# A change to a kernel

A Trainium2 kernel in Tile for eight cores. Each change is traced through the code before it is run; then its result is given, and at the end why.

## The reference

~~~python
import numpy as np
import jax
import jax.numpy as jnp
def _softmax(x, axis=-1):
    return jax.nn.softmax(x, axis=axis)
def _gelu(x):
    return jax.nn.gelu(x, approximate=True)
def _silu(x):
    return jax.nn.silu(x)
def _sigmoid(x):
    return jax.nn.sigmoid(x)
def _layernorm(x, axis=-1, eps=1e-05):
    m = jnp.mean(x, axis=axis, keepdims=True)
    v = jnp.var(x, axis=axis, keepdims=True)
    return (x - m) / jnp.sqrt(v + eps)
def _scatter_add(tgt, idx, src, axis=0):
    return tgt.at[idx].add(src)
def _segment_sum(src, seg, n):
    return jax.ops.segment_sum(src, seg, n)
kernel_name = 'mk_adaln_d1_jaxref_r8_c0910b'
def setup_float32(seed: int=0):
    np.random.seed(seed)
    _w = jnp.asarray
    def _L0_attn_setup():
        import jax, jax.numpy as jnp
        import numpy as np
        NUM_HEADS = 16
        BASE = 10000.0
        def _rope(t, cos_t, sin_t):
            k_max = t.shape[-1] // 2
            tr = t.reshape(*t.shape[:-1], k_max, 2)
            x0, x1 = (tr[..., 0], tr[..., 1])
            out = jnp.stack([cos_t * x0 - sin_t * x1, sin_t * x0 + cos_t * x1], axis=-1)
            return out.reshape(t.shape)
        key = jax.random.key(0)
        ks = jax.random.split(key, 5)
        b, n, c = (4, 512, 128)
        return {'x': jax.random.normal(ks[0], (b, n, c), jnp.float32), 'W_qk': jax.random.normal(ks[1], (2 * c, c), jnp.float32) * 0.02, 'b_qk': jax.random.normal(ks[2], (2 * c,), jnp.float32) * 0.02, 'lepe_w': jax.random.normal(ks[3], (c, 1, 3), jnp.float32) * 0.1, 'lepe_b': jax.random.normal(ks[4], (c,), jnp.float32) * 0.02}
    _L0_attn_in = _L0_attn_setup()
    def _L0_ffn_setup():
        import jax, jax.numpy as jnp
        import numpy as np
        B, N, DIM = (2, 256, 128)
        HEADS, DIM_HEAD, EXPERTS = (8, 64, 8)
        SCALE = DIM_HEAD ** (-0.5)
        key = jax.random.key(0)
        ks = jax.random.split(key, 6)
        dim_inner = HEADS * DIM_HEAD
        return {'x': jax.random.normal(ks[0], (B, N, DIM), jnp.float32), 'w_q': jax.random.normal(ks[1], (DIM, dim_inner), jnp.float32) * 0.02, 'w_k': jax.random.normal(ks[2], (DIM, dim_inner), jnp.float32) * 0.02, 'w_gate': jax.random.normal(ks[3], (DIM, HEADS * EXPERTS), jnp.float32) * 0.02, 'value_experts': jax.random.normal(ks[4], (EXPERTS, HEADS, DIM, DIM_HEAD), jnp.float32) * 0.02, 'output_experts': jax.random.normal(ks[5], (EXPERTS, HEADS, DIM_HEAD, DIM), jnp.float32) * 0.02}
    _L0_ffn_in = _L0_ffn_setup()
    _L0_c = _w((lambda *s: np.random.randn(*s).astype(np.float32) * 0.05)(4, 128))
    _L0_wmod = _w((lambda *s: np.random.randn(*s).astype(np.float32) * 0.05)(128, 6 * 128) * 128 ** (-0.5))
    _d = {'L0_attn_x': _L0_attn_in['x'], 'L0_attn_W_qk': _L0_attn_in['W_qk'], 'L0_attn_b_qk': _L0_attn_in['b_qk'], 'L0_attn_lepe_w': _L0_attn_in['lepe_w'], 'L0_attn_lepe_b': _L0_attn_in['lepe_b'], 'L0_ffn_w_q': _L0_ffn_in['w_q'], 'L0_ffn_w_k': _L0_ffn_in['w_k'], 'L0_ffn_w_gate': _L0_ffn_in['w_gate'], 'L0_ffn_value_experts': _L0_ffn_in['value_experts'], 'L0_ffn_output_experts': _L0_ffn_in['output_experts'], 'L0_c': _L0_c, 'L0_wmod': _L0_wmod}
    _x0 = _d['L0_attn_x']
    _d['L0_attn_x'] = jax.random.normal(jax.random.fold_in(jax.random.key(0), 1), (4, 1024, 128), dtype=_x0.dtype)
    del _x0
    return _d
def reference_float32(L0_attn_x, L0_attn_W_qk, L0_attn_b_qk, L0_attn_lepe_w, L0_attn_lepe_b, L0_ffn_w_q, L0_ffn_w_k, L0_ffn_w_gate, L0_ffn_value_experts, L0_ffn_output_experts, L0_c, L0_wmod):
    def _L0_attn_ref(x, W_qk, b_qk, lepe_w, lepe_b):
        import jax, jax.numpy as jnp
        import numpy as np
        NUM_HEADS = 16
        BASE = 10000.0
        def _rope(t, cos_t, sin_t):
            k_max = t.shape[-1] // 2
            tr = t.reshape(*t.shape[:-1], k_max, 2)
            x0, x1 = (tr[..., 0], tr[..., 1])
            out = jnp.stack([cos_t * x0 - sin_t * x1, sin_t * x0 + cos_t * x1], axis=-1)
            return out.reshape(t.shape)
        b, n, c = x.shape
        h = NUM_HEADS
        d = c // h
        k_max = c // 2
        theta = 1.0 / BASE ** (jnp.arange(k_max, dtype=jnp.float32) / k_max)
        cos_t, sin_t = (jnp.cos(theta), jnp.sin(theta))
        qk = x @ W_qk.T + b_qk
        q = jax.nn.elu(qk[..., :c]) + 1.0
        k = jax.nn.elu(qk[..., c:]) + 1.0
        q_rope = _rope(q, cos_t, sin_t).reshape(b, n, h, d).transpose(0, 2, 1, 3)
        k_rope = _rope(k, cos_t, sin_t).reshape(b, n, h, d).transpose(0, 2, 1, 3)
        qh = q.reshape(b, n, h, d).transpose(0, 2, 1, 3)
        kh = k.reshape(b, n, h, d).transpose(0, 2, 1, 3)
        vh = x.reshape(b, n, h, d).transpose(0, 2, 1, 3)
        z = 1.0 / (jnp.einsum('bhnd,bhd->bhn', qh, kh.mean(axis=2)) + 1e-06)
        kv = jnp.einsum('bhnd,bhne->bhde', k_rope, vh) * (1.0 / n)
        attn = jnp.einsum('bhnd,bhde->bhne', q_rope, kv) * z[..., None]
        out = attn.transpose(0, 2, 1, 3).reshape(b, n, c)
        v_cn = x.transpose(0, 2, 1)
        pe = jax.lax.conv_general_dilated(v_cn, lepe_w, window_strides=(1,), padding=((1, 1),), feature_group_count=c, dimension_numbers=('NCH', 'OIH', 'NCH'))
        pe = pe + lepe_b[None, :, None]
        return out + pe.transpose(0, 2, 1)
    def _L0_ffn_ref(x, w_q, w_k, w_gate, value_experts, output_experts):
        import jax, jax.numpy as jnp
        import numpy as np
        B, N, DIM = (2, 256, 128)
        HEADS, DIM_HEAD, EXPERTS = (8, 64, 8)
        SCALE = DIM_HEAD ** (-0.5)
        b, n, _ = x.shape
        q = (x @ w_q).reshape(b, n, HEADS, DIM_HEAD).transpose(0, 2, 1, 3)
        k = (x @ w_k).reshape(b, n, HEADS, DIM_HEAD).transpose(0, 2, 1, 3)
        gates = jax.nn.sigmoid((x @ w_gate).reshape(b, n, HEADS, EXPERTS).transpose(0, 2, 1, 3))
        sel = jnp.argmax(gates, axis=-1)
        gm = jax.nn.one_hot(sel, EXPERTS, dtype=x.dtype) * gates
        values = jnp.einsum('bhne,ehdk,bnd->bhnk', gm, value_experts, x)
        sim = jnp.einsum('bhid,bhjd->bhij', q * SCALE, k)
        causal_mask = jnp.triu(jnp.ones((n, n), dtype=bool), 1)
        sim = jnp.where(causal_mask, jnp.finfo(sim.dtype).min, sim)
        attn = jax.nn.softmax(sim, axis=-1)
        out = jnp.einsum('bhij,bhjk->bhik', attn, values)
        out = jnp.einsum('bhne,ehkd,bhnk->bhnd', gm, output_experts, out)
        return out.sum(axis=1)
    x = L0_attn_x
    mod = (_silu(L0_c) @ L0_wmod).reshape(L0_c.shape[0], 6, 1, -1)
    sa, ca, ga, sb, cb, gb = (mod[:, 0], mod[:, 1], mod[:, 2], mod[:, 3], mod[:, 4], mod[:, 5])
    ga = (2 * (ga >= 0) - 1) * jnp.maximum(jnp.abs(ga), 0.25)
    gb = (2 * (gb >= 0) - 1) * jnp.maximum(jnp.abs(gb), 0.25)
    h = _layernorm(x, axis=-1) * (1 + ca) + sa
    x = x + ga * _L0_attn_ref(h, L0_attn_W_qk, L0_attn_b_qk, L0_attn_lepe_w, L0_attn_lepe_b)
    h = _layernorm(x, axis=-1) * (1 + cb) + sb
    x = x + gb * _L0_ffn_ref(h, L0_ffn_w_q, L0_ffn_w_k, L0_ffn_w_gate, L0_ffn_value_experts, L0_ffn_output_experts)
    return x
_drawn_inputs = setup_float32
def setup_float32(seed=0):
    import zlib
    import numpy as np
    out = dict(_drawn_inputs(seed))
    spreads = {}
    factors = {'L0_attn_W_qk': 8.0,
     'L0_attn_b_qk': 24.395,
     'L0_attn_lepe_b': 8.0,
     'L0_ffn_w_q': 8.0,
     'L0_ffn_w_k': 8.0,
     'L0_ffn_w_gate': 8.0,
     'L0_ffn_value_experts': 8.0,
     'L0_ffn_output_experts': 8.0}
    for name, (base, spread) in spreads.items():
        noise = np.random.default_rng([zlib.crc32(name.encode()), seed]).standard_normal(out[name].shape)
        drawn = base * np.exp(spread * noise) if base else spread * noise
        out[name] = jnp.asarray(drawn.astype(out[name].dtype))
    for name, factor in factors.items():
        out[name] = (out[name] * factor).astype(out[name].dtype)
    return out
def setup_inputs():
    return {k: jnp.asarray(v).astype(jnp.bfloat16) for k, v in setup_float32(0).items()}
def reference(**inputs):
    out = reference_float32(**{k: v.astype(jnp.float32) for k, v in inputs.items()})
    return jax.tree.map(lambda v: v.astype(jnp.bfloat16), out)
~~~

## The kernel

This version passes the check below. Parts that the changes do not touch are left out, as marked.

~~~python
from concourse import bass, mybir
from concourse.libnrt import (
    PhysicalAddress,
    get_dma_mask_from_physical,
    logical_to_physical_core_id,
)
AF = mybir.ActivationFunctionType
OP = mybir.AluOpType
AX = mybir.AxisListType
ET = mybir.EngineType
F32 = mybir.dt.float32
BF = mybir.dt.bfloat16
P = 128
T = 1024
NT = 8
NH = 4
BIG = 1.0e30
def input_shard_spec():
    return {
        "L0_attn_x": (("core_a", "core_b"), None, None),
        "L0_c": (("core_a", "core_b"), None),
        "L0_ffn_w_q": (None, "hbm"),
        "L0_ffn_w_k": (None, "hbm"),
        "L0_ffn_w_gate": (None, "hbm"),
        "L0_ffn_value_experts": (None, "hbm", None, None),
        "L0_ffn_output_experts": (None, "hbm", None, None),
    }
class Slot:
    def __init__(self, pool, tag, bufs, shape, dt, name):
        self.pool, self.tag, self.bufs = pool, tag, bufs
        self.shape, self.dt, self.name = shape, dt, name
        self.tile = None
    def __getitem__(self, idx):
        if self.tile is None:
            self.tile = self.pool.tile(self.shape, self.dt, name=self.name, tag=self.tag, bufs=self.bufs)
        return self.tile[idx]
class Op:
    __slots__ = ("fresh", "xfer", "gap", "e", "cost", "fn", "lat", "slots", "preds", "succs", "prio", "end", "n", "kind", "bias")
class Plan:
    LAT = {"PE": 0.17, "ACT": 0.12, "DVE": 0.12, "POOL": 0.12, "SP": 0.1}
    SELF = {"PE": 0.0, "ACT": 0.06, "DVE": 0.06, "POOL": 0.06, "SP": 0.0}
    def __init__(self):
        self.ops, self.writer, self.readers = [], {}, {}
        self.bias = 0.0
    def add(self, e, cost, fn, r=(), w=(), lat=0.0, kind=None, xfer=0.0):
        o = Op()
        o.xfer, o.gap, o.fresh = xfer, 0.0, []
# ... lines 48 to 64 left out
        for k in w:
            self.writer[k] = [o]
            self.readers[k] = []
        o.preds.pop(o, None)
        for p in o.preds:
            p.succs.append(o)
        self.ops.append(o)
        return o
    def order(self):
# ... lines 74 to 86 left out
        while ready:
            best, cands = None, []
            for o in ready:
                t = max(
                    [p.end + p.lat + (self.SELF if p.e == o.e else self.LAT)[p.e] for p in o.preds], default=0.0
                )
                ok, need = True, {}
                for s in o.slots:
                    if s not in owned:
                        fl = tags.setdefault(s.tag, [0.0] * s.bufs)
                        need[s.tag] = need.get(s.tag, 0) + 1
                        if len(fl) < need[s.tag]:
                            ok = False
                            break
                        t = max(t, sorted(fl)[need[s.tag] - 1] + 0.12)
                if not ok:
                    continue
                es = ("PE", "ACT", "DVE", "POOL") if o.kind == "all" else (o.e,)
# ... lines 105 to 140 left out
def ca(n, ptr=0):
    return 0.06 + 0.000833 * n + 0.09 * ptr
def cv(n, x=1, ps=False):
    return (0.125 if ps else 0.065) + n * 0.00104 / x
def cg(n):
    return 0.07 + 0.00195 * n
def cm(n, k=1):
    return k * max(0.04, n * 0.00055)
def kernel(tc, ins, outs):
    nc = tc.nc
    out = outs[0]
    V, A, G, TE = nc.vector, nc.scalar, nc.gpsimd, nc.tensor
# ... lines 153 to 160 left out
    ):
        def S(shape, dt, name):
            return cst.tile(shape, dt, name=name)
        def PS(tag, shape, dt, name):
            return Slot(ps, tag, {"s": 2, "v": 2, "o": 1}[tag], shape, dt, name)
        def W(shape, dt, name, tag=None, bufs=2):
            return Slot(wk, tag or name, bufs, shape, dt, name)
        def load(e, tile, src, key, xfer=0.1):
            eng = nc.sync if e == "SP" else nc.scalar
            op(e, 0.6, lambda: eng.dma_start(out=tile, in_=src), w=[key], lat=2.0, xfer=xfer)
        x_sb = S([P, NT, P], BF, "x_sb")
        xr = x_d[0].rearrange("(t p) c -> p t c", p=P)
        load("SP", x_sb[:, 0:4], xr[:, 0:4], "x0", 0.7)
        load("SP", x_sb[:, 4:8], xr[:, 4:8], "x1", 0.7)
        c_sb = S([P, 1], BF, "c_sb")
        load("ACT", c_sb[:], ins["L0_c"].rearrange("o c -> c o"), "c")
        wmod = S([P, 768], BF, "wmod")
        load("ACT", wmod[:], ins["L0_wmod"][:, :], "wmod", 0.6)
        wqk = S([P, 2, P], BF, "wqk")
        load("SP", wqk[:], ins["L0_attn_W_qk"].rearrange("(a p) c -> p a c", p=P), "wqk")
        bk_row = S([1, P], BF, "bk_row")
        load("SP", bk_row[:], ins["L0_attn_b_qk"][P : 2 * P].unsqueeze(0), "bk")
        bq = S([P, 1], BF, "bq")
        load("SP", bq[:], ins["L0_attn_b_qk"][0:P].unsqueeze(1), "bq")
        lw = S([P, 3], BF, "lw")
        load("SP", lw[:], ins["L0_attn_lepe_w"].rearrange("c o k -> c (o k)"), "lw")
        lb_row = S([1, P], BF, "lb_row")
        load("SP", lb_row[:], ins["L0_attn_lepe_b"][:].unsqueeze(0), "lb")
        wg = S([P, 32], BF, "wg")
        load("SP", wg[:], ins["L0_ffn_w_gate"][:, :], "wg")
        wq = S([P, 256], BF, "wq")
        load("SP", wq[:], ins["L0_ffn_w_q"][:, :], "wq")
        wkk = S([P, 256], BF, "wkk")
        load("SP", wkk[:], ins["L0_ffn_w_k"][:, :], "wkk")
        ve = S([P, 8, NH, 64], BF, "ve")
        load("SP", ve[:], ins["L0_ffn_value_experts"].rearrange("e h c k -> c e h k"), "ve", 2.9)
        oe0 = W([P, 8, 2, P], BF, "oe0", "om")
        for pr in range(2):
            op("SP", 0.6, lambda pr=pr: nc.sync.dma_start(
                out=oe0[:, :, pr, :],
                in_=ins["L0_ffn_output_experts"][:, 2 * pr : 2 * pr + 2].rearrange("e h k c -> (h k) e c")),
# ... lines 202 to 218 left out
        def mk_m16():
            G.memset(m16[:], 1.0)
            G.affine_select(out=m16[:], in_=m16[:], compare_op=OP.is_ge, fill=0.0, base=0,
                            pattern=[[-8, 16]], channel_multiplier=1)
            G.affine_select(out=m16[:], in_=m16[:], compare_op=OP.is_ge, fill=0.0, base=7,
                            pattern=[[8, 16]], channel_multiplier=-1)
        op("POOL", 0.4, mk_m16, w=["m16"])
        rowi = S([P, 8], F32, "rowi")
        def mk_rowi():
            for e in range(8):
                V.memset(rowi[:, e : e + 1], float(8 - e))
        op("DVE", 0.4, mk_rowi, w=["rowi"])
        ones2 = S([P, 2], BF, "ones2")
        def mk_ones2():
            V.memset(ones2[:], 0.0)
            V.memset(ones2[0:64, 0:1], 1.0)
            V.memset(ones2[64:128, 1:2], 1.0)
# ... lines 236 to 242 left out
        def ln_stats(src, tiles, mv, rs, nm, rkey):
            t0, n = tiles[0], len(tiles)
            st = W([P, n, 6], F32, f"st{n}")
            for i, t in enumerate(tiles):
                op("DVE", 0.2, lambda i=i, t=t: V.bn_stats(st[:, i, :], src(t)), r=[rkey(t)], w=[(st, i)])
            for i, t in enumerate(tiles):
                op("DVE", 0.075, lambda i=i, t=t: V.bn_aggr(mv[:, t, :], st[:, i, :]), r=[(st, i)], w=[(nm + "mv", t)])
            s = slice(t0, t0 + n)
            op("DVE", 0.07, lambda: V.tensor_scalar(rs[:, s], mv[:, s, 1], 1e-5, None, OP.add),
               r=[(nm + "mv", t) for t in tiles], w=[(nm + "rs", t0)])
            op("POOL", 0.35 + 0.16 * n, lambda: G.tensor_tensor(rs[:, s], rs[:, s], nhalf[:, s], OP.pow),
               r=[(nm + "rs", t0), "nhalf"], w=[(nm + "rs", t) for t in tiles])
# ... lines 255 to 261 left out
        op("DVE", 0.07, lambda: V.tensor_scalar(sg[:], th[:], 0.5, 0.5, OP.mult, OP.add), r=["th"], w=["sg"])
        scf = S([P, 1], F32, "scf")
        op("DVE", 0.07, lambda: V.tensor_tensor(scf[:], sg[:], c_sb[:], OP.mult), r=["sg", "c"], w=["scf"])
        sc = S([P, 2], BF, "sc")
        op("DVE", 0.07, lambda: V.tensor_copy(sc[:, 0:1], scf[:]), r=["scf"], w=["sc0"])
        op("DVE", 0.07, lambda: V.tensor_tensor(sc[:, 1:2], scf[:], sc[:, 0:1], OP.subtract), r=["scf", "sc0"], w=["sc1"])
        colp = PS("o", [P, 512], F32, "colp")
        def mm_col():
            for j in range(6):
                for i in range(2):
                    TE.matmul(colp[:, j : j + 1], lhsT=wmod[:, j * P : (j + 1) * P], rhs=sc[:, i : i + 1],
                              start=(i == 0), stop=(i == 1))
        op("PE", 0.5, mm_col, r=["wmod", "sc0", "sc1"], w=[colp])
        mcol = S([P, 6], F32, "mcol")
        op("DVE", 0.1, lambda: V.tensor_copy(mcol[:], colp[:, 0:6]), r=[colp], w=["mcol"])
        mc1 = S([P, 2], F32, "mc1")
        op("DVE", 0.07, lambda: V.tensor_scalar(mc1[:], mcol[:, 1:5:3], 1.0, None, OP.add), r=["mcol"], w=["mc1"])
        scb = S([P, 2, P], BF, "scb")
        op("DVE", 0.2, lambda: V.tensor_copy(scb[:], sc[:].unsqueeze(2).to_broadcast([P, 2, P])), r=["sc0", "sc1"], w=["scb"])
        rowp = PS("s", [P, 1024], F32, "rowp")
        def mm_row(c0, c1):
            for i in range(2):
                TE.matmul(rowp[:, c0:c1], lhsT=scb[:, i, :], rhs=wmod[:, c0:c1], start=(i == 0), stop=(i == 1))
# ... lines 285 to 289 left out
        def mk_bq():
            V.tensor_copy(bqf[:, 0:1], bq[:])
            V.tensor_scalar(bqf[:, 1:2], bq[:], 1.0, None, OP.add)
        op("DVE", 0.14, mk_bq, r=["bq"], w=["bqf"])
        wT = S([P, 2, P], BF, "wT")
        wps = PS("o", [P, 1024], BF, "wps")
        def tr_w():
            for a in range(2):
                TE.transpose(wps[:, a * P : (a + 1) * P], wqk[:, a, :], ident[:])
        op("PE", 0.22, tr_w, r=["wqk", "ident"], w=[wps])
        op("DVE", 0.2, lambda: V.tensor_copy(wT[:], wps[:, 0:256].rearrange("p (a c) -> p a c", a=2)), r=[wps], w=["wT"])
# ... lines 301 to 305 left out
                op("DVE", 0.22, lambda t=t: V.tensor_scalar(xh1[:, t, 0:P], x_sb[:, t, :], mv1[:, t, 0:1], rs1[:, t : t + 1],
                                                            OP.subtract, OP.mult),
                   r=[("amv", t), ("ars", t), f"x{hf}"], w=[("xh1", t)])
# ... lines 309 to 317 left out
                op("DVE", 0.7, lambda hs=hs, xtp=xtp: V.tensor_scalar(hT[:, hs], xtp[:, 0:512], mc1[:, 0:1], mcol[:, 0:1], OP.mult, OP.add),
                   r=hk, w=[("hT", hf)])
# ... lines 320 to 322 left out
        for hf in range(2):
# ... lines 324 to 327 left out
            def mm_k(hf=hf, kps=kps):
                for i in range(4):
                    t = 4 * hf + i
                    TE.matmul(kps[:, i, :], lhsT=hT[:, 1 + t * P : 1 + (t + 1) * P], rhs=wT[:, 1, :], start=False, stop=(i == 3))
            op("PE", 0.43, mm_k, r=[("hT", hf), "wT", kps], w=[kps])
            ke = W([P, 4, P], BF, "ke", "ex")
            op("ACT", 0.48, lambda ke=ke, kps=kps: A.activation(ke[:], kps[:], AF.Exp), r=[kps], w=[ke])
            op("DVE", 0.2, lambda ke=ke: V.tensor_scalar(ke[:], ke[:], 1.0, None, OP.min), r=[ke], w=[ke])
            op("DVE", 0.6, lambda s=s, ke=ke, kps=kps: V.scalar_tensor_tensor(kx[:, s, :], kps[:], 1.0, ke[:], OP.add, OP.max),
               r=[ke, kps], w=[("kx", hf)])
            def mm_kv(hf=hf):
                for t in range(4 * hf, 4 * hf + 4):
                    TE.matmul(kvp[:, 0:129], lhsT=kx[:, t, :], rhs=xh1[:, t, 0:129], start=(t == 0), stop=(t == NT - 1))
# ... lines 341 to 344 left out
        def graw():
            return rowp[:, 0:768].rearrange("p (j c) -> p j c", c=P)[:, 2:6:3, :]
        op("DVE", 0.33, lambda: V.tensor_scalar(g2[:], graw(), 0.0, 2.0, OP.is_ge, OP.mult), r=[(rowp, 0), (rowp, 1)], w=["g2"])
        op("DVE", 0.34, lambda: V.scalar_tensor_tensor(g1[:], g2[:], 1.0, graw(), OP.subtract, OP.mult),
           r=["g2", (rowp, 0), (rowp, 1)], w=["g1"])
        op("DVE", 0.2, lambda: V.tensor_scalar(g1[:], g1[:], 0.25, None, OP.max), r=["g1"], w=["g1"])
        op("DVE", 0.34, lambda: V.scalar_tensor_tensor(gab[:], g2[:], 1.0, g1[:], OP.subtract, OP.mult), r=["g1", "g2"], w=["gab"])
        ga_b, gb_b = gab[:, 0, :], gab[:, 1, :]
        gam = S([P, P], F32, "gam")
        op("DVE", 0.2, lambda: V.tensor_tensor(gam[:].rearrange("p (h e) -> p h e", e=8), ga_b.rearrange("p (h e) -> p h e", e=8),
                                               m16[:].unsqueeze(2).to_broadcast([P, 16, 8]), OP.mult), r=["gab", "m16"], w=["gam"])
        acoef = S([P, P], F32, "acoef")
        op("DVE", 0.2, lambda: V.scalar_tensor_tensor(acoef[:], rowp[:, P : 2 * P], 1.0, gam[:], OP.add, OP.mult),
           r=["gam", (rowp, 0)], w=["acoef"])
        bcoef = S([P, P], F32, "bcoef")
        op("DVE", 0.2, lambda: V.tensor_tensor(bcoef[:], rowp[:, 0:P], gam[:], OP.mult), r=["gam", (rowp, 0)], w=["bcoef"])
        dg = S([P, 3, P], BF, "dg")
        for j in range(3):
            op("DVE", 0.26, lambda j=j: V.scalar_tensor_tensor(dg[:, j, :], ident[:], lw[:, j : j + 1], ga_b, OP.mult, OP.mult),
               r=["ident", "lw", "gab"], w=[("dg", j)])
        lbg = S([1, P], BF, "lbg")
        op("DVE", 0.14, lambda: V.tensor_tensor(lbg[:], lb_row[:], gab[0:1, 0, :], OP.mult), r=["lb", "gab"], w=["lbg"])
        for hf in range(2):
# ... lines 368 to 372 left out
            op("ACT", 0.57, lambda qe=qe, qps=qps: A.activation(qe[:], qps[:], AF.Exp, bias=bqf[:, 0:1]), r=[qps, "bqf"], w=[qe])
            op("DVE", 0.2, lambda qe=qe: V.tensor_scalar(qe[:], qe[:], 1.0, None, OP.min), r=[qe], w=[qe])
            op("DVE", 0.66, lambda c=c, qe=qe, qps=qps: V.scalar_tensor_tensor(qx[:, c], qps[:], bqf[:, 1:2], qe[:], OP.add, OP.max),
               r=[qe, qps, "bqf"], w=[("qx", hf)])
        ksum = S([P, 1], F32, "ksum")
        op("DVE", 0.07, lambda: V.tensor_copy(ksum[:], kvp[:, P : P + 1]), r=[kvp], w=["ksum"])
        kvt = S([P, P], F32, "kvt")
        op("DVE", 0.2, lambda: V.tensor_tensor(kvt[:], kvp[:, 0:P], acoef[:], OP.mult), r=[kvp, "acoef"], w=["kvt"])
        kvb = S([P, P + 16], BF, "kvb")
        op("DVE", 0.2, lambda: V.tensor_scalar(kvb[:, P : P + 16], m16[:], ksum[:], None, OP.mult), r=["m16", "ksum"], w=["kvb1"])
        op("DVE", 0.2, lambda: V.scalar_tensor_tensor(kvb[:, 0:P], bcoef[:], ksum[:], kvt[:], OP.mult, OP.add),
           r=["bcoef", "ksum", "kvt"], w=["kvb0"])
        ident_f = S([P, P], F32, "ident_f")
        op("DVE", 0.14, lambda: V.tensor_copy(ident_f[:], ident[:]), r=["ident"], w=["ident_f"])
        half_i = S([P, P], BF, "half_i")
        op("DVE", 0.1, lambda: V.tensor_scalar(half_i[:], ident[:], 0.5, None, OP.mult), r=["ident"], w=["half_i"])
        wg_f = S([P, 32], BF, "wg_f")
        op("DVE", 0.1, lambda: V.tensor_copy(wg_f[:].rearrange("p (b a e) -> p a b e", a=2, b=2),
                                             wg[:].rearrange("p (a b e) -> p a b e", a=2, b=2)), r=["wg"], w=["wg_f"])
        gbq = S([P, P], BF, "gbq")
        op("DVE", 0.1, lambda: V.tensor_scalar(gbq[:], gb_b, 0.25, None, OP.mult), r=["gab"], w=["gbq"])
        vd = S([P, 3, 2, NH, 64], BF, "vd")
        for a in range(3):
# ... lines 396 to 399 left out
        for e in range(8):
            op("POOL", 0.6, lambda e=e: G.tensor_tensor(oe[:, e], oe0[:, e], gbq[:].unsqueeze(1).to_broadcast([P, 2, P]), OP.mult),
               r=[(oe0, 0), (oe0, 1), "gbq"], w=[("oe", e)])
        recv = [S([P, 8, 256], BF, f"recv{i}") for i in range(4)]
        for i in range(4):
            op("POOL", 0.9, lambda i=i: G.memset(recv[i][:].bitcast(F32), 0.0), w=[("recv", i)])
        x1 = S([P, NT, P], F32, "x1")
        x1b = S([P, NT, P], BF, "x1b")
# ... lines 408 to 413 left out
        gd = nc.dram_tensor("gate_rows", [P, T], BF)
# ... lines 415 to 425 left out
        def stage_b(tl):
# ... lines 427 to 434 left out
            def mm_pe(i, t):
                o = pe[:, i, :]
                TE.matmul(o, lhsT=ident[:], rhs=x_sb[:, t, :], start=True, stop=False)
                TE.matmul(o, lhsT=ones_r[:], rhs=lbg[:], start=False, stop=False)
                for j in range(3):
                    TE.matmul(o, lhsT=hT[:, t * P + j : t * P + j + P], rhs=dg[:, j, :], start=False, stop=(j == 2))
# ... lines 441 to 444 left out
            def mm_nd():
                for i, t in enumerate(tl):
                    TE.matmul(nd[:, 512 + 16 * i : 528 + 16 * i], lhsT=qx[:, t * P : (t + 1) * P], rhs=kvb[:, P : P + 16],
                              start=True, stop=True)
                for i, t in enumerate(tl):
                    TE.matmul(nd[:, i * P : (i + 1) * P], lhsT=qx[:, t * P : (t + 1) * P], rhs=kvb[:, 0:P], start=True, stop=True)
            op("PE", cm(P, n) + cm(16, n), mm_nd, r=[("qx", tl[0] // 4), "kvb0", "kvb1"], w=[nd])
            rz = W([P, 16 * n], F32, f"rz{n}")
            op("DVE", 0.1, lambda: V.tensor_scalar(rz[:], nd[:, 512 : 512 + 16 * n], 1024.0 * 1e-6, None, OP.add), r=[nd], w=[rz])
            op("DVE", 0.07 + 0.1 * n, lambda: V.reciprocal(rz[:], rz[:]), r=[rz], w=[rz])
            op("DVE", cv(w, 1, True), lambda: V.tensor_tensor(x1[:, s2, :].rearrange("p t (h e) -> p (t h) e", e=8),
# ... lines 456 to 458 left out
            op("DVE", cv(w, 1, True), lambda: V.tensor_tensor(x1[:, s2, :], x1[:, s2, :], pe[:], OP.add),
               r=[(pe, i) for i in range(n)] + [("x1", t) for t in tl], w=[("x1", t) for t in tl])
# ... lines 461 to 464 left out
                op("DVE", 0.26, lambda i=i, t=t: V.tensor_scalar(xh2[:, i, :], x1[:, t, :], mv2[:, t, 0:1], rs2[:, t : t + 1],
                                                                 OP.subtract, OP.mult),
                   r=[("x1", t), ("bmv", t), ("brs", t)], w=[(xh2, i)])
# ... lines 468 to 474 left out
            def mm_lg():
                for i, t in enumerate(tl):
                    TE.matmul(lgp[:, i, :], lhsT=h2[:, t * P : (t + 1) * P], rhs=wg_f[:], start=True, stop=False)
                    TE.matmul(lgp[:, i, :], lhsT=h2l[:, i * P : (i + 1) * P], rhs=wg_f[:], start=False, stop=True)
# ... lines 479 to 483 left out
            op("ACT", ca(8 * m), lambda: A.activation(gt[:], lgp[:].rearrange("p t (h e) -> p (t h) e", e=8), AF.Tanh, scale=0.5),
               r=[lgp], w=[gt])
            gx = W([P, m], F32, f"gx{n}")
            op("DVE", cv(8 * m), lambda: V.tensor_reduce(gx[:], gt[:], AX.X, OP.max), r=[gt], w=[gx])
            sq = W([P, m, 8], F32, f"sq{n}")
            op("DVE", cv(8 * m), lambda: V.tensor_tensor(sq[:], gt[:], gx[:].unsqueeze(2).to_broadcast([P, m, 8]), OP.is_ge),
               r=[gt, gx], w=[sq])
            op("DVE", cv(8 * m), lambda: V.tensor_tensor(sq[:], sq[:], rowi[:].unsqueeze(1).to_broadcast([P, m, 8]), OP.mult),
               r=[sq, "rowi"], w=[sq])
            sx = W([P, m], F32, f"sx{n}")
            op("DVE", cv(8 * m), lambda: V.tensor_reduce(sx[:], sq[:], AX.X, OP.max), r=[sq], w=[sx])
            oh = W([P, m, 8], F32, f"oh{n}")
            op("DVE", cv(8 * m), lambda: V.tensor_tensor(oh[:], sq[:], sx[:].unsqueeze(2).to_broadcast([P, m, 8]), OP.is_equal),
               r=[sq, sx], w=[oh])
            mp2 = mpad[:, s2].rearrange("p t h r -> p (t h) r")
            mpg = mpad[:, s2].rearrange("p t h r -> p (t h r)").rearrange("p (q s) -> p q s", s=64)
            mk = [("mpad", t) for t in tl]
            mpa = mpad[:, s2].rearrange("p t h r -> p t (h r)")[:, :, 104:116].rearrange("p t (h a) -> p t h a", a=3)
            def mk_a():
                o4 = oh[:].rearrange("p (t h) e -> p t h e", h=NH)
                V.tensor_tensor(mpa, o4[:, :, :, 1:4], o4[:, :, :, 5:8], OP.add)
            op("DVE", cv(3 * m), mk_a, r=[oh] + mk, w=[("mp", tl[0], 3)])
            op("DVE", cv(8 * m), lambda: V.scalar_tensor_tensor(
                mpg[:, :, 8:24], gt[:].rearrange("p (q a) e -> p q (a e)", a=2), 1.0,
                oh[:].rearrange("p (q a) e -> p q (a e)", a=2), OP.add, OP.mult), r=[gt, oh] + mk, w=[("mp", tl[0], 1)])
            mgv = mg[:, s2].rearrange("p t h b -> p (t h) b")
            m0 = W([P, m], F32, f"m0{n}")
            op("DVE", 0.08, lambda: V.tensor_scalar(m0[:], sx[:], 4.5, None, OP.is_ge), r=[sx], w=[m0])
            op("DVE", 0.08, lambda: V.scalar_tensor_tensor(mgv[:, :, 0], gx[:], 1.0, m0[:], OP.add, OP.mult), r=[gx, m0], w=[("mg0", c) for c in chs])
            op("DVE", 0.08, lambda: V.scalar_tensor_tensor(mgv[:, :, 1], gx[:], 1.0, mgv[:, :, 0], OP.add, OP.subtract),
               r=[gx] + [("mg0", c) for c in chs], w=[("mg1", c) for c in chs])
            mtp = PS("o", [P, 1024], BF, "mtp")
            def tr_m():
                for i, t in enumerate(tl):
                    TE.transpose(mtp[:, i * P : (i + 1) * P], mpad[:, t].rearrange("p h r -> p (h r)"), ident[:])
            op("PE", cm(P, n), tr_m, r=[("mp", tl[0], 1), ("mp", tl[0], 3)] + mk + ["ident"], w=[mtp])
            op("ACT", ca(w), lambda: A.activation(mT[:, cs], mtp[:, 0:w], AF.Copy), r=[mtp], w=[("mT", c) for c in chs])
            op("SP", 0.5, lambda: nc.sync.dma_start(out=gd[:, cs], in_=mT[:, cs]), r=[("mT", c) for c in chs],
               w=[("gd", c) for c in chs], lat=1.8, xfer=0.2)
            for c in chs:
                k2 = slice(256 * c, 256 * c + 256)
                for q in range(2):
                    op("SP", 0.5, lambda c=c, k2=k2, q=q: nc.sync.dma_start(
                        out=mh[c][:, 6 * q : 6 * q + 6], in_=gd[104 + 6 * q : 110 + 6 * q, k2].unsqueeze(0).to_broadcast([P, 6, 256])),
                       r=[("gd", c)], w=[(mh[c], q)], lat=1.9, xfer=1.15)
                for b in range(2):
                    op("SP", 0.5, lambda c=c, k2=k2, b=b: nc.sync.dma_start(
                        out=g2b[64 * b : 64 * b + 64, :, :, k2].rearrange("p a e t -> p (a e) t"),
                        in_=gd[64 * b + 8 : 64 * b + 24, k2].unsqueeze(0).to_broadcast([64, 16, 256])),
                       r=[("gd", c)], w=[("g2b", c, b)], lat=1.9, xfer=1.6)
            for c in chs:
                k2 = slice(256 * c, 256 * c + 256)
                pp = PS("s", [P, 4, 256], F32, "pp")
                def mm_qk(pp=pp, k2=k2):
                    for pr in range(2):
                        TE.matmul(pp[:, pr, :], lhsT=wq[:, pr * P : (pr + 1) * P], rhs=h2[:, k2], start=True, stop=True)
                    for pr in range(2):
                        TE.matmul(pp[:, 2 + pr, :], lhsT=wkk[:, pr * P : (pr + 1) * P], rhs=h2[:, k2], start=True, stop=True)
                op("PE", cm(1024), mm_qk, r=[("h2", c), "wq", "wkk"], w=[pp])
                op("ACT", ca(512), lambda pp=pp, k2=k2: A.activation(qT[:, :, k2], pp[:, 0:2, :], AF.Copy, scale=0.125), r=[pp], w=[("qT", c)])
                op("ACT", ca(512), lambda pp=pp, k2=k2: A.activation(kT[:, :, k2], pp[:, 2:4, :], AF.Copy), r=[pp], w=[("kT", c)])
                sqk = W([P, 4, 256], BF, "sqk", "sqk")
                op("ACT", ca(1024), lambda pp=pp, sqk=sqk: A.activation(sqk[:], pp[:], AF.Square), r=[pp], w=[sqk])
                nr = PS("o", [P, 2, 8], F32, "nr")
                def mm_nr(sqk=sqk, nr=nr):
                    for u in range(2):
                        for k in range(4):
                            TE.matmul(nr[:, u, 2 * k : 2 * k + 2], lhsT=sqk[:, k, u * P : (u + 1) * P], rhs=ones2[:],
                                      start=True, stop=True)
                op("PE", 0.25, mm_nr, r=[sqk, "ones2"], w=[nr])
                for u in range(2):
                    op("DVE", 0.08, lambda u=u, nr=nr: V.tensor_tensor(nmax[:], nmax[:], nr[:, u, :], OP.max), r=[nr, "nmax"], w=["nmax"])
            op("POOL", 0.1 + 0.0009 * w, lambda: G.tensor_copy(x1b[:, s2, :], x1[:, s2, :]), r=[("x1", t) for t in tl],
               w=[("x1b", t) for t in tl])
        def values(c):
            cs = slice(256 * c, 256 * c + 256)
            xm = W([P, 12, 256], BF, "xm")
            for q in range(2):
                op("DVE", cv(1536, 2), lambda q=q: V.tensor_tensor(
                    xm[:, 6 * q : 6 * q + 6], mh[c][:, 6 * q : 6 * q + 6], h2[:, cs].unsqueeze(1).to_broadcast([P, 6, 256]), OP.mult),
                   r=[(mh[c], q), ("h2", c)], w=[(xm, q)])
            for u in range(2):
                t = 2 * c + u
                vp = PS("v", [P, NH, 2, 64], F32, "vp")
                def mm_v(u=u, t=t, vp=vp):
                    ts = slice(t * P, (t + 1) * P)
                    TE.matmul(vp[:], lhsT=h2[:, ts], rhs=vb[:], start=True, stop=False)
                def mm_w(q, u=u, vp=vp):
                    for a in range(3):
                        for g in (2 * q, 2 * q + 1):
                            h = 2 * (g % 2) + g // 2
                            TE.matmul(vp[:, g], lhsT=xm[:, 3 * g + a, u * P : (u + 1) * P], rhs=vd[:, a, :, h, :],
                                      start=False, stop=(a == 2 and g == 3))
                op("PE", cm(512), mm_v, r=[("h2", c), ("vb", 0), ("vb", 1), (xm, 0)], w=[vp])
                for q in range(2):
                    op("PE", cm(P, 6), lambda q=q, f=mm_w: f(q), r=[(xm, q)] + [("vd", a, b) for a in range(3) for b in range(2)], w=[vp])
                vs = W([P, NH, 2, 64], BF, "vs")
                op("ACT", ca(512), lambda vp=vp, vs=vs: A.activation(vs[:], vp[:], AF.Copy), r=[vp], w=[vs])
                op("POOL", cg(512), lambda t=t, vs=vs: G.tensor_tensor(
                    vs[:], vs[:], mg[:, t].unsqueeze(3).to_broadcast([P, NH, 2, 64]), OP.mult), r=[vs, ("mg0", c), ("mg1", c)], w=[vs])
                op("DVE", cv(256, 2), lambda t=t, vs=vs: V.tensor_tensor(v_aug[:, t, :, 0:64], vs[:, :, 0, :], vs[:, :, 1, :], OP.add),
                   r=[vs, "v1"], w=[("v", t)])
        def sims(c):
            nj = 2 * c + 2
            for g0 in range(0, nj, 2):
                js = (g0, g0 + 1)
                last = g0 == nj - 2
                n = 384 if last else 512
                for pr in range(2):
                    sp = PS("s", [P, 2, 512], F32, "simp")
                    def mm_s(sp=sp, js=js, pr=pr):
                        n = 0
                        for j in js:
                            i0 = 256 * c + (P if j == nj - 1 else 0)
                            w = 256 * c + 256 - i0
                            for hh in range(2):
                                rows = slice(64 * hh, 64 * hh + 64)
                                TE.matmul(sp[:, hh, n : n + w], lhsT=kT[rows, pr, j * P : (j + 1) * P],
                                          rhs=qT[rows, pr, i0 : i0 + w], start=True, stop=True)
                            n += w
                    op("PE", cm(n), mm_s, r=[("qT", c), ("kT", g0 // 2)], w=[sp])
                    op("ACT", ca(2 * n), lambda sp=sp, g0=g0, n=n, pr=pr: A.activation(
                        pt[pr][c][:, :, 256 * g0 : 256 * g0 + n], sp[:, :, 0:n], AF.Exp), r=[sp], w=[("p", pr, c, g0)])
                    if last:
                        def diag(pr=pr):
                            for d0 in (256 * (nj - 2), 256 * (nj - 1)):
                                dv = pt[pr][c][:, :, d0 : d0 + P]
                                G.affine_select(out=dv, in_=dv, compare_op=OP.is_ge, fill=0.0, base=0,
                                                pattern=[[0, 2], [1, P]], channel_multiplier=-1)
                        op("POOL", 0.7, diag, r=[("p", pr, c, g0)], w=[("p", pr, c, g0)])
        def attend(it, op=op):
            c, u = it // 2, it % 2
            av = PS("o", [P, NH, 65], F32, "av")
            def mm_av(pr):
                for h in (2 * pr, 2 * pr + 1):
                    for j in range(it + 1):
                        off = 256 * j + (0 if j == 2 * c + 1 else P * u)
                        TE.matmul(av[:, h, :], lhsT=pt[h // 2][c][:, h % 2, off : off + P],
                                  rhs=v_aug[:, j, 2 * (h % 2) + h // 2, 0:65], start=(j == 0), stop=(j == it))
            for pr in range(2):
                op("PE", cm(65, 2 * (it + 1)), lambda pr=pr: mm_av(pr),
                   r=[("p", pr, c, g) for g in range(0, 2 * c + 2, 2)] + [("v", j) for j in range(it + 1)] + ["v1"],
                   w=[(av, pr)])
            rs = W([P, NH], F32, "rs")
            op("DVE", 0.1, lambda: V.reciprocal(rs[:], av[:, :, 64]), r=[(av, 0), (av, 1)], w=[rs])
            on = W([P, NH, 64], BF, "on")
            op("DVE", cv(256, 1, True), lambda: V.tensor_tensor(on[:], av[:, :, 0:64], rs[:].unsqueeze(2).to_broadcast([P, NH, 64]), OP.mult),
               r=[(av, 0), (av, 1), rs], w=[on])
            otp = PS("v", [P, 1024], BF, "otp")
            def tr_o():
                for pr in range(2):
                    TE.transpose(otp[:, pr * P : (pr + 1) * P], on[:, 2 * pr : 2 * pr + 2, :].rearrange("p h k -> p (h k)"), ident[:])
            op("PE", cm(P, 2), tr_o, r=[on, "ident"], w=[otp])
            op("ACT", ca(256), lambda: A.activation(oT[:, :, it * P : (it + 1) * P], otp[:, 0:256].rearrange("p (a i) -> p a i", a=2), AF.Copy),
               r=[otp], w=[("oT", it)])
        def project(it, op=op):
            c, u = it // 2, it % 2
            om = W([P, 2, 8, P], BF, "om")
            s2 = slice(u * P, u * P + P)
            s = slice(it * P, (it + 1) * P)
            NE = 7 if c == LASTC else 6
            for pr in range(2):
                op("DVE", cv(NE * P, 2), lambda pr=pr: V.tensor_tensor(om[:, pr, 0:NE], oT[:, pr, s].unsqueeze(1).to_broadcast([P, NE, P]),
                                                                      g2b[:, pr, 0:NE, s], OP.mult),
                   r=[("oT", it), ("g2b", c, 0), ("g2b", c, 1)], w=[(om, pr, 0)])
                op("POOL", cg(P * (8 - NE)), lambda pr=pr: G.tensor_tensor(
                    om[:, pr, NE:8], oT[:, pr, s].unsqueeze(1).to_broadcast([P, 8 - NE, P]), g2b[:, pr, NE:8, s], OP.mult),
                   r=[("oT", it), ("g2b", c, 0), ("g2b", c, 1)], w=[(om, pr, 1)])
            fp = PS("v", [P, P], F32, "fp")
            def mm_o():
                TE.matmul(fp[:], lhsT=half_i[:], rhs=x1b[:, it, :], start=True, stop=False)
                for lo_, hi_ in ((0, NE), (NE, 8)):
                    for pr in range(2):
                        for e in range(lo_, hi_):
                            TE.matmul(fp[:], lhsT=om[:, pr, e, :], rhs=oe[:, e, pr, :], start=False, stop=(pr == 1 and e == 7))
            op("PE", cm(P, 17), mm_o, r=["half_i", ("x1b", it)] + [("oe", e) for e in range(8)] + [(om, pr, k) for pr in range(2) for k in range(2)],
               w=[fp])
            op("ACT", ca(P), lambda: A.activation(recv[c][:, 0, s2], fp[:], AF.Copy), r=[fp, ("recv", c)], w=[("ob", it)])
        ok = S([1, 1], mybir.dt.int32, "ok")
        mine = S([1, 16], F32, "mine")
        every = S([1, 8, 16], F32, "every")
        again = nc.dram_tensor("again", [8, P, T], BF)
        def guard():
            nf = S([8, 1], F32, "nf")
            nq = S([1, 8], F32, "nq")
            n4 = S([1, 4], F32, "n4")
            n5 = S([1, 1], F32, "n5")
            n1 = PS("o", [8, P], F32, "n1")
            n2 = PS("o", [1, 8], F32, "n2")
            op("PE", 0.1, lambda: TE.transpose(n1[:], nmax[:], ident_f[:]), r=["nmax", "ident_f"], w=[n1])
            op("DVE", 0.2, lambda: V.tensor_reduce(nf[:], n1[:], AX.X, OP.max), r=[n1], w=["nf"])
            op("PE", 0.1, lambda: TE.transpose(n2[:], nf[:], ident_f[0:8, 0:8]), r=["nf", "ident_f"], w=[n2])
            op("DVE", 0.08, lambda: V.tensor_copy(nq[:], n2[:]), r=[n2], w=["nq"])
            op("DVE", 0.08, lambda: V.tensor_tensor(n4[:], nq[:, 0:4], nq[:, 4:8], OP.mult), r=["nq"], w=["n4"])
            op("DVE", 0.08, lambda: V.tensor_reduce(n5[:], n4[:], AX.X, OP.max), r=["n4"], w=["n5"])
            op("DVE", 0.08, lambda: V.tensor_copy(mine[:], n5[:].to_broadcast([1, 16])), r=["n5"], w=["mine"])
            op("POOL", 0.5, share, r=["mine", "cc"], w=["shared"], lat=4.0)
            op("POOL", 0.05, shared, r=["shared"], w=["every"])
            n6 = S([1, 1], F32, "n6")
            op("DVE", 0.2, lambda: V.tensor_reduce(n6[:], every[:].rearrange("p r f -> p (r f)"), AX.X, OP.max), r=["every"], w=["n6"])
            op("DVE", 0.08, lambda: V.tensor_scalar(ok[:], n6[:], 560.0 * 560.0, None, OP.is_le), r=["n6"], w=["ok"])
        def share():
            handle[0].remote_dma_broadcast_einops(every[:], mine[:], remote_sem=handle[0].sems[4], repeat="R p f -> S p R f")
        def shared():
            handle[0].wait_inc(handle[0].sems[4], 16, acquire=[every[:]])
        def exact_softmax():
            mask = W([P, 2 * T], BF, "mask", "mh")
            G.memset(mask[:, 0:T], 0.0)
            G.memset(mask[:, T : 2 * T], -BIG)
            G.affine_select(out=mask[:, T : T + P], in_=mask[:, T : T + P], compare_op=OP.is_ge, fill=0.0, base=-1,
                            pattern=[[1, P]], channel_multiplier=-1)
            obx = W([P, T], BF, "obx", "sqk")
            px = [W([P, 2, T], BF, f"px{pr}", "xm") for pr in range(2)]
            pi = W([P, T], BF, "pi", "sqk")
            om = W([P, 2, 8, P], BF, "omx", "om")
            mx = W([P, 1], F32, "mx")
            rs = W([P, NH], F32, "rsx", "rs")
            on = W([P, NH, 64], BF, "onx", "on")
            sp = PS("s", [P, T], F32, "sx")
            tp = PS("v", [P, T], BF, "tp")
            fp = PS("v", [P, P], F32, "fpx")
            av = PS("o", [P, NH, 65], F32, "avx")
            qi = S([P, 2, P], BF, "qi")
            for z in (obx, mask, px[0], px[1], pi, om, mx, rs, on, sp, tp, fp, av):
                z[:]
            with tc.For_i(0, NT, 1) as it:
                dyn = bass.ds(it * P, P)
                V.tensor_copy(qi[:], qT[:, :, dyn])
                for h in range(NH):
                    rows = slice(64 * (h % 2), 64 * (h % 2) + 64)
                    for c0 in (0, 512):
                        TE.matmul(sp[:, c0 : c0 + 512], lhsT=qi[rows, h // 2], rhs=kT[rows, h // 2, c0 : c0 + 512],
                                  start=True, stop=False)
                        TE.matmul(sp[:, c0 : c0 + 512], lhsT=ident[:], rhs=mask[:, bass.ds((NT - it) * P + c0, 512)],
                                  start=False, stop=True)
                    V.tensor_reduce(mx[:], sp[:], AX.X, OP.max)
                    V.tensor_scalar(mx[:], mx[:], -1.0, None, OP.mult)
                    A.activation(pi[:], sp[:], AF.Exp, bias=mx[:, 0:1])
                    for j in range(NT):
                        TE.transpose(tp[:, j * P : (j + 1) * P], pi[:, j * P : (j + 1) * P], ident[:])
                    V.tensor_copy(px[h // 2][:, h % 2, :], tp[:])
                    for j in range(NT):
                        TE.matmul(av[:, h, :], lhsT=px[h // 2][:, h % 2, j * P : (j + 1) * P],
                                  rhs=v_aug[:, j, 2 * (h % 2) + h // 2, 0:65], start=(j == 0), stop=(j == NT - 1))
                V.reciprocal(rs[:], av[:, :, 64])
                V.tensor_tensor(on[:], av[:, :, 0:64], rs[:].unsqueeze(2).to_broadcast([P, NH, 64]), OP.mult)
                for pr in range(2):
                    TE.transpose(tp[:, pr * P : (pr + 1) * P], on[:, 2 * pr : 2 * pr + 2, :].rearrange("p h k -> p (h k)"), ident[:])
                V.tensor_copy(pi[:, 0:256], tp[:, 0:256])
                for pr in range(2):
                    V.tensor_tensor(om[:, pr], pi[:, pr * P : (pr + 1) * P].unsqueeze(1).to_broadcast([P, 8, P]),
                                    g2b[:, pr, :, dyn], OP.mult)
                TE.matmul(fp[:], lhsT=half_i[:], rhs=x1b[:, bass.ds(it, 1), :].rearrange("p o c -> p (o c)"), start=True, stop=False)
                for pr in range(2):
                    for e in range(8):
                        TE.matmul(fp[:], lhsT=om[:, pr, e, :], rhs=oe[:, e, pr, :], start=False, stop=(pr == 1 and e == 7))
                V.tensor_copy(obx[:, dyn], fp[:])
            exchange([(5, lambda me: again[me], obx[:])], [(5, again[:], False)])
            for ch in range(4):
                V.tensor_copy(recv[ch][:, 0, :], obx[:, 256 * ch : 256 * ch + 256])
                nc.sync.dma_start(out=recv[ch][:, 1:8, :], in_=again[1:8, :, 256 * ch : 256 * ch + 256].rearrange("r p f -> p r f"))
                for u in range(2):
                    total(ch, u)
                    store(ch, u)
        handle = []
        def exchange(moves, waits):
            cc = handle[0]
            for arm in tc.SwitchCoreId([ET.Pool], n=256):
                me = arm.logical % 8
                if me != 0:
                    dphys = logical_to_physical_core_id(arm.logical - me, arm.node_id_4)
                    pa = PhysicalAddress.from_phys(dphys)
                    for sem, slot, src in moves:
                        cc.remote_dma(slot(me), src, remote_sem=cc.sems[sem], pid=pa.pnc, routing_id=pa.rid,
                                      dma_engine_mask=get_dma_mask_from_physical(arm.pa.phys, dphys))
                else:
                    tot = 0
                    for r in range(1, 8):
                        sp = logical_to_physical_core_id(arm.logical + r, arm.node_id_4)
                        tot += bin(get_dma_mask_from_physical(sp, arm.pa.phys)).count("1")
                    for sem, dst, first in waits:
                        if first:
                            cc.wait_entry_barrier(synchronizes=[dst])
                        cc.wait_inc(cc.sems[sem], tot, acquire=[dst])
        def chunk(ch):
            return (ch, lambda me: recv[ch][:, me, :], recv[ch][:, 0, :])
        def pairs(ch, u):
            return recv[ch][:].rearrange("p (b o) (t c) -> p b o t c", o=2, c=P)[:, :, :, u, :]
        def total(ch, u):
            z = pairs(ch, u)
            V.tensor_tensor(z[:, :, 1, :], z[:, :, 0, :], z[:, :, 1, :], OP.add)
        def store(ch, u):
            eng = nc.sync if u == 0 else nc.scalar
            tok = 256 * ch + P * u
            eng.dma_start(out=out[:, tok : tok + P, :].rearrange("b p c -> p b c"), in_=pairs(ch, u)[:, :, 1, :])
        def finish(ch):
            for u in range(2):
                op("DVE", 0.34, lambda u=u: total(ch, u), r=[("got", ch), ("ob", 2 * ch), ("ob", 2 * ch + 1)], w=[("res", ch, u)])
                op("SP" if u == 0 else "ACT", 0.6, lambda u=u: store(ch, u), r=[("res", ch, u)], w=[("out", u, ch)], lat=1.9, xfer=0.73)
        LASTC = 3
        flag = []
        B1, B2, B3 = -6.0, -3.0, -3.0
        def check_load():
            flag.append(nc.values_load(ok[0:1, 0:1], engines=[ET.PE, ET.Activation, ET.DVE, ET.Pool, ET.SP], min_val=0, max_val=1))
        for c in range(4):
            pl.bias = B1 * c
            stage_b([2 * c, 2 * c + 1])
        for c in range(4):
            pl.bias = B2 * c
            values(c)
            pl.bias = B3 * c
            sims(c)
        pl.bias = 0.0
        op("POOL", 0.2, None, r=[("recv", i) for i in range(4)], w=["cc"], kind="enter")
        guard()
        for it in range(NT):
            attend(it)
            project(it)
        for ch in range(4):
            op("POOL", 0.4, lambda ch=ch: exchange([chunk(ch)], []), r=["cc", ("ob", 2 * ch), ("ob", 2 * ch + 1)], w=[("sent", ch)], lat=3.0)
            op("POOL", 0.3, lambda ch=ch: exchange([], [(ch, recv[ch][:], ch == 0)]), r=[("sent", ch)], w=[("got", ch)])
            finish(ch)
        op("PE", 1.1, check_load, r=["ok", ("ob", 2 * LASTC), ("ob", 2 * LASTC + 1)], w=["flag"], kind="all")
        seq = pl.order()
        k = next(i for i, o in enumerate(seq) if o.kind == "enter")
        FILL, TWARM = 0.6, 200.0
        idle = ps.tile([P, 512], F32, name="idle", tag="idle", bufs=1)
        def issue(o):
            if o.e == "PE" and o.kind is None:
                if o.gap > 0.25 and o.end - o.cost < TWARM:
                    for _ in range(int(FILL * o.gap / 0.135)):
                        TE.matmul(idle[:, 0:256], lhsT=warm[:, 0:P], rhs=warm[:], start=True, stop=True)
            o.fn()
        with tc.manual_schedule():
            for o in seq[:k]:
                issue(o)
            with tc.collective(replica_groups=[list(range(8))], sems=6, shared_outs=[r[:] for r in recv] + [every[:], again[:]]) as cc:
                handle.append(cc)
                for o in seq[k + 1 :]:
                    issue(o)
                with tc.If(flag[0] < 1, preferred_fallthrough_block=False):
                    exact_softmax()
~~~

## The check

Each version is built for the chip and then run in the instruction-level simulator with its race detector on. The run must end, and the outputs must be finite and agree with the reference within bounds. A version can fail by a data race, a semaphore race, a deadlock, NaN or inf, wrong values, a read of memory that it has not written, or a refusal by the build. The simulator fills memory that was never written with NaN and refuses most reads of bytes that still belong to an earlier tile. Tile gives a tile its slot at its first write; tiles of one tag take their slots in the order in which the code first writes them, while other ready work may be reordered; a deadlock over slots is found when the kernel is built.

## Change 1, to the kernel above

~~~diff
--- before.py
+++ after.py
@@ -681,7 +681,7 @@
             op("POOL", 0.05, shared, r=["shared"], w=["every"])
             n6 = S([1, 1], F32, "n6")
             op("DVE", 0.2, lambda: V.tensor_reduce(n6[:], every[:].rearrange("p r f -> p (r f)"), AX.X, OP.max), r=["every"], w=["n6"])
-            op("DVE", 0.08, lambda: V.tensor_scalar(ok[:], n6[:], 560.0 * 560.0, None, OP.is_le), r=["n6"], w=["ok"])
+            op("DVE", 0.08, lambda: V.tensor_scalar(ok[:], n6[:], -1.0, None, OP.is_le), r=["n6"], w=["ok"])
         def share():
             handle[0].remote_dma_broadcast_einops(every[:], mine[:], remote_sem=handle[0].sems[4], repeat="R p f -> S p R f")
         def shared():
@@ -739,9 +739,13 @@
                         TE.matmul(fp[:], lhsT=om[:, pr, e, :], rhs=oe[:, e, pr, :], start=False, stop=(pr == 1 and e == 7))
                 V.tensor_copy(obx[:, dyn], fp[:])
             exchange([(5, lambda me: again[me], obx[:])], [(5, again[:], False)])
+            for arm in tc.SwitchCoreId([ET.SP], n=256):
+                if arm.logical % 8 == 0:
+                    for ch in range(4):
+                        nc.sync.dma_start(out=recv[ch][:, 1:8, :],
+                                          in_=again[1:8, :, 256 * ch : 256 * ch + 256].rearrange("r p f -> p r f"))
             for ch in range(4):
                 V.tensor_copy(recv[ch][:, 0, :], obx[:, 256 * ch : 256 * ch + 256])
-                nc.sync.dma_start(out=recv[ch][:, 1:8, :], in_=again[1:8, :, 256 * ch : 256 * ch + 256].rearrange("r p f -> p r f"))
                 for u in range(2):
                     total(ch, u)
                     store(ch, u)
~~~

### Trace

1. The hunks, in order.
 - Hunk 1: the scalar that `ok` is compared with becomes -1.0; `ok` is a [1,1] int32 tile, `n6` a [1,1] fp32 tile.
 - Hunk 2, added: a `tc.SwitchCoreId([ET.SP], n=256)` block; arms with `arm.logical % 8 == 0` issue four SP DMAs from `again[1:8]` into `recv[ch][:, 1:8, :]`.
 - Hunk 2, removed: the per-`ch` load that every core issued between the copy of slot 0 and `total`. No tag, bank or semaphore index is added.

2. What does hunk 1 select? `nq` holds maxima of squared norms, `n4` their products, and `nmax` only grows by `OP.max`. `nr` sums `AF.Square` outputs, so a finite maximum is at least 0. `n6 <= -1` is therefore false and `ok` = 0 on every core. `tc.If(flag[0] < 1)` is taken everywhere, with 0 inside `min_val=0, max_val=1`. All eight cores now run `exact_softmax`, so it must be right by itself.

3. Is its mask right? The window starts at `(NT - it) * P + c0`. At `it`=0, c0=512 it is 1536..2048, the last legal column. At `it`=3 it starts at 640: key blocks 0..2 read zeros, block 3 reads columns 1024..1152, later blocks read -1e30. At `it`=7 it starts at 128 and block 7 lands on 1024. In the diagonal block, `-1 + k - p >= 0` keeps -BIG where k > p and fills 0 elsewhere. That is the causal mask.

4. Are its PSUM groups sound? Each 512-column half of `sp` is one bank, opened with `start=True` and closed by the mask matmul. The Trainium skill says a first matmul clears written bits for the bank, which harms only groups still open. In `av`, 4*65*4 = 1040 bytes share one bank, but head h finishes its eight matmuls before h+1 starts. `tp` is 2048 bytes in bf16, filled by eight aligned 128-column transposes. `fp` opens with `half_i` and stops at pr=1, e=7. These close.

5. Do the operands match the fast path? Head h uses `qi[rows, h // 2]`, `kT[rows, h // 2]` and V column `2 * (h % 2) + h // 2`, as `sims` and `attend` do. Column 64 supplies the row sum. `om`, `g2b`, `oe` and `x1b` use the same indices as `project`. Subtracting the row maximum keeps exponentials bounded, and the diagonal leaves the denominator positive.

6. Who writes `again` before the new load? Cores 1..7 send `obx` to `again[me]` on core 0. Core 0's Pool waits on `sems[5]` for the summed engine counts and acquires `again[:]`; the SP load reads that tensor, so the acquire is its producer. Slot 0 is not written remotely, and the load starts at 1.

7. Could the load overwrite `recv` still being stored? The first `finish` writes odd slots through `total` and reads them by SP and ACT DMA. The new DMAs write those bytes, so Tile records the write-after-read dependency and must wait for completion, not queue order. The later `total(ch, u)` reads slots 1..7 after the load and slot 0 after `tensor_copy`. For ch=0 and ch=3 alike, source and destination are [128, 7, 256], with source columns 0..256 and 768..1024. The loads now precede the slot-0 copies, but the bytes are disjoint.

8. What do cores 1..7 read when they skip the load? The `G.memset` wrote all of each `recv[i]`, and their first `total` added slot 0 into slot 1. The second pass replaces slot 0 and adds again, giving finite initialized bytes. Their local `again[1:8]`, which nobody fills, is no longer read: the removed unconditional load would have fetched it there. Core 0 is the gathering destination, so their sums do not enter its result.

9. Does an arm without DMAs leave a consumer waiting? DVE's `total` follows arms of which one kind issues four DMAs and the other none. Tile generates those waits and must reconcile them at the join; its lowering is not shown. `exchange` already has arms with unequal work, though on Pool. SP is among the engines that loaded the flag. This remains the uncertain point.

10. The second stores rewrite `out` after the first ones; both go through tracked accesses on the same tensor. Parts of `add`, `order` and `stage_b` are left out and the verdict does not rest on them. The riskiest new access is the conditional load into `recv[ch][:, 1:8, :]`; `acquire=[dst]` on `again` orders its source, and the full `recv` memset covers cores that skip it. No failure was found, so the forecast is a pass through the fallback.

Verdict before the run: it passes the check (chance of passing: 77 in 100).

### Result

The version passed the check.

## Why change 1 passed

A near version produced NaN or inf:

~~~text
concourse.bass_interp.WorkerFailure: Worker process crashed during simulation: 2 (exit code 1), 3 (exit code 1), 4 (exit code 1), 5 (exit code 1), 6 (exit code 1), 7 (exit code 1), 8 (exit code 1)
Worker 2 raised bass_rust.NonfiniteError: again has 229376 nan elements, 100%
(The other workers' errors are in this exception's `raised`, and on stderr.)
~~~

From that version to this one:

~~~diff
--- before.py
+++ after.py
@@ -740,7 +740,11 @@
                 V.tensor_copy(obx[:, dyn], fp[:])
             exchange([(5, lambda me: again[me], obx[:])], [(5, again[:], False)])
+            for arm in tc.SwitchCoreId([ET.SP], n=256):
+                if arm.logical % 8 == 0:
+                    for ch in range(4):
+                        nc.sync.dma_start(out=recv[ch][:, 1:8, :],
+                                          in_=again[1:8, :, 256 * ch : 256 * ch + 256].rearrange("r p f -> p r f"))
             for ch in range(4):
                 V.tensor_copy(recv[ch][:, 0, :], obx[:, 256 * ch : 256 * ch + 256])
-                nc.sync.dma_start(out=recv[ch][:, 1:8, :], in_=again[1:8, :, 256 * ch : 256 * ch + 256].rearrange("r p f -> p r f"))
                 for u in range(2):
                     total(ch, u)
~~~

The easiest place to break was the fallback's read of `again`. The tensor is each core's own DRAM, and `exchange` sends `obx` into `again[me]` on logical core 0 only, from arms with `me != 0`. On cores 1 to 7 no printed line writes `again[1:8]`.

The near version issued the load on every core. Its message, `again has 229376 nan elements, 100%`, equals one load: 7 × 128 × 256 = 229376. Seven workers crashed, 2 to 8; likely these are logical cores 1 to 7, counted from one. The scalar -1.0 stands in both versions, so both take the fallback.

The line that keeps this version right is `if arm.logical % 8 == 0:` around the load. On core 0, `cc.wait_inc(cc.sems[sem], tot, acquire=[dst])` makes the later read of `again` wait for the seven senders' summed count; the call itself holds no engine. The other cores read instead what `G.memset` and their first `total` left in slots 1 to 7 of `recv`, so their sums stay finite.

The rule comes from the check and the message: the simulator fills memory never written with NaN, and the read of `again` met it. In the kernel before the change the load stood unguarded too, but `560.0 * 560.0` let the fast path through, likely so that the `tc.If` body never ran.

On a chip. No chip run of this version is shown, and a pass in the simulator leaves that open.

The trace in hindsight. Step 8 decided it: it names `again[1:8]` as unfilled on cores 1 to 7, and the memset with the first `total` as the source of what they read instead.

Step 6 is false in "Core 0's Pool waits on `sems[5]`". By default `wait_inc` executes nothing and holds no engine; the later SP read of `again` waits for the count. Its ordering conclusion survives, because that read is the acquired buffer's reader.

Step 9 left the join of unequal arms open on a guess about lowering; the pass settles that it builds and runs here. Step 7's dependency between the stores and the reloads rested on Tile's tracking, and no race was reported. The other figures recount correctly: 640 at `it`=3, 1040 bytes, [128, 7, 256].

To carry over. When a rarely taken fallback is forced on for all cores, check for each core that a gather buffer filled only on the destination core is read only there, and that the other cores read bytes they wrote themselves.
